# A change to a kernel

A Trainium2 kernel in raw Bass. Each change is traced through the code before it is run; then its result is given, and at the end why.

## The inputs

The reference program's inputs, by name, type and shape:

~~~text
x: float32 [2, 1024, 256]
ctx_1024: float32 [2, 77, 256]
g_xattn: float32 [2]
g_ffn: float32 [2]
L0_xattn_W: float32 [256, 256]
L0_xattn_b: float32 [256]
L0_ffn_ln1_g: float32 [256]
L0_ffn_ln1_b: float32 [256]
L0_ffn_w1: float32 [1024, 256]
L0_ffn_b1: float32 [1024]
L0_ffn_ln2_g: float32 [1024]
L0_ffn_ln2_b: float32 [1024]
L0_ffn_w2: float32 [256, 1024]
L0_ffn_b2: float32 [256]
L1_xattn_Wk1: float32 [256, 256]
L1_xattn_Wq1: float32 [256, 256]
L1_xattn_Wv1: float32 [256, 256]
L1_xattn_Wk2: float32 [256, 256]
L1_xattn_Wq2: float32 [256, 256]
L1_xattn_Wv2: float32 [256, 256]
L1_xattn_W1: float32 [256, 256]
L1_xattn_b1: float32 [256]
L1_xattn_W2: float32 [256, 256]
L1_xattn_b2: float32 [256]
L1_xattn_gamma: float32 [256]
L1_xattn_beta: float32 [256]
L1_ffn_Wg: float32 [256, 8]
L1_ffn_bg: float32 [8]
L1_ffn_W1: float32 [8, 256, 1024]
L1_ffn_b1: float32 [8, 1024]
L1_ffn_W2: float32 [8, 1024, 256]
L1_ffn_b2: float32 [8, 256]
~~~

## The kernel

This version passes the check below. Parts that the changes do not touch are left out, as marked.

~~~python
from contextlib import ExitStack
import concourse.bass as bass
from concourse import mybir
F32 = mybir.dt.float32
BF16 = mybir.dt.bfloat16
I32 = mybir.dt.int32
U32 = mybir.dt.uint32
ALU = mybir.AluOpType
ACT = mybir.ActivationFunctionType
X = mybir.AxisListType.X
P = 128
MAGIC = 1.5 * 2.0 ** 23
# ... lines 13 to 20 left out
):
    B, S, D = x.shape
    C = ctx_in.shape[1]
    H = w1.shape[0]
    E = Wg.shape[1]
    DC, HC = D // P, H // P
    NT = B * S // P
    TB = S // P
    G = 4
    GB = TB // G
    NG = NT // G
    DV = D + C
    K = 2
    SLOTS = B * S * K
    TILES = (SLOTS + E * (P - 1)) // P
    U = 3
    TURN = 2 * U
    assert D == 256 and S == 1024 and H == 1024 and TILES % U == 0 and TB == GB * G
    EW = 2 * DC * H + 2 * HC * D
# ... lines 40 to 45 stand in the diff
    out_tiles = out.rearrange("b (t p) d -> p (b t) d", p=P)
    with ExitStack() as stack:
        def sem(name):
            return stack.enter_context(nc.semaphore(name))
        def keep(name, shape, dt=F32):
            return stack.enter_context(nc.sbuf_tensor(name, shape, dt))
        ps = stack.enter_context(nc.psum_tensor("ps", [P, 8, 512], F32))
        def bank(k):
            return ps[:, k, :]
        def bank16(k):
            return ps[:, k, :].bitcast(BF16)
        res = keep("res", [P, NT, D])
        EWS = keep("EWS", [P, E, EW], BF16)
# ... lines 59 to 71 left out
        e2b_s = keep("e2b_s", [E, D])
        zero_col = keep("zero_col", [P, 1])
        def expert_w1(e, part):
            return EWS[:, e, part * DC * H:(part + 1) * DC * H].rearrange("p (c h) -> p c h", c=DC)
        def expert_w2(e, part):
            base = 2 * DC * H + part * HC * D
# ... lines 78 to 86 left out
        def carve(sizes, place=spare):
            at, views = 0, []
            for n in sizes:
                views.append(place[:, at:at + n])
                at += n
            assert at <= place.shape[1]
            return views
        early3 = ExitStack()
        stack.enter_context(early3)
        def sb3(name, shape, dt=F32):
            return early3.enter_context(nc.sbuf_tensor(name, shape, dt))
# ... lines 98 to 107 left out
        def sb12(name, shape, dt=F32):
            return st12.enter_context(nc.sbuf_tensor(name, shape, dt))
# ... lines 110 to 133 left out
        def sb1(name, shape, dt=F32):
            return s1.enter_context(nc.sbuf_tensor(name, shape, dt))
# ... lines 136 to 149 left out
        s1.close()
        y2_v, v2_v, _, g2_v, bb2_v, b1_v = carve([2 * H, 2 * H, NG * G * D + NG * DC * G * P - 4 * H, H, H, H])
# ... lines 152 to 154 left out
        s2 = ExitStack()
        def sb2(name, shape, dt=F32):
            return s2.enter_context(nc.sbuf_tensor(name, shape, dt))
# ... lines 158 to 165 left out
        vmax = sb2("vmax", [P, 2])
        sx2 = sb2("sx2", [P, 2])
        outscale = sb2("outscale", [P, 2])
# ... lines 169 to 176 stand in the diff
        Pr, PT = P_v, PT_v
        ffT = first_v.rearrange("p (g c s) -> p g c s", g=GB, c=DC)
        preT = then_v.rearrange("p (g c s) -> p g c s", g=GB, c=DC)
        split3 = then_v.bitcast(BF16).rearrange("p (g j n) -> p g j n", g=GB, j=G)
        s3 = ExitStack()
        def sb3o(name, shape, dt=F32):
            return s3.enter_context(nc.sbuf_tensor(name, shape, dt))
        VP = sb3o("VP", [P, TB, DV])
        acc = sb3o("acc", [P, B, GB, G, D])
        s2raw = sb3o("s2raw", [P, B, GB, G, C])
        negmax = sb3o("negmax", [P, TB])
        rowsum = sb3o("rowsum", [P, TB])
        rowinv = sb3o("rowinv", [P, TB])
# ... lines 190 to 192 left out
        s3.close()
        early3.close()
        s5 = ExitStack()
        def sb5(name, shape, dt=F32):
            return s5.enter_context(nc.sbuf_tensor(name, shape, dt))
        NTK = NT * K
        weight = sb5("weight", [P, NT, K])
# ... lines 200 to 246 stand in the diff
        both = EWS[:, 0, :].bitcast(F32).rearrange("p (g j k d) -> p g j k d", g=2, j=G, k=K)
        stage_done, waited_alone = sem("stage_done"), sem("waited_alone")
# ... lines 249 to 251 left out
        block_in = [sem("block_in0"), sem("block_in1")]
        block_high, block_split = sem("block_high"), sem("block_split")
# ... lines 254 to 267 left out
        c_scores, c_max, c_exp, c_pT_psum, c_pT, c_att, c_acc = (sem(n) for n in (
            "c_scores", "c_max", "c_exp", "c_pT_psum", "c_pT", "c_att", "c_acc"))
# ... lines 270 to 273 left out
        d_pre, d_hT, d_norm3, d_relu, d_n4, d_hi, d_lo, d_n4T, d_stored = (sem(n) for n in (
            "d_pre", "d_hT", "d_norm3", "d_relu", "d_n4", "d_hi", "d_lo", "d_n4T", "d_stored"))
# ... lines 276 to 278 left out
        r_shift, r_combine, r_cT_psum, r_cT, r_b2, r_b2_in = (sem(n) for n in (
            "r_shift", "r_combine", "r_cT_psum", "r_cT", "r_b2", "r_b2_in"))
# ... lines 281 to 287 left out
        def wait_alone(eng, s, n):
            eng.wait_ge(s, n)
            eng.sem_inc(waited_alone, 1)
# ... lines 291 to 297 stand in the diff
                self.full = [sem(f"{name}_full{k}") for k in range(size)]
                self.read = [sem(f"{name}_read{k}") for k in range(size)]
# ... lines 300 to 305 left out
            def bank(self, *which):
                return bank(self.first + self.use(*which) % self.size)
# ... lines 308 to 312 left out
            def fill(self, eng, *which):
# ... lines 314 to 316 left out
                return self.bank(*which), self.full[n % self.size]
        a_ring = Ring("a_ring", 0, 6, (("hT", 2), ("scores", 1), ("pT", 1), ("att", 2), ("qT", 1)), NG)
        d_ring = Ring("d_ring", 5, 3, (("pT", 1), ("att", 2), ("nT", 2), ("pre", 2), ("ff", 2), ("n4T", 2),
                                       ("logits", 1)), GB)
        def cols(ap, n):
# ... lines 322 to 327 stand in the diff
        def _(sp):
            def vec(dst, src, s):
                sp.dma_start(dst, src.partition_broadcast(P)).then_inc(s, 16)
            def mat(dst, src, s):
                sp.dma_start(dst, src.rearrange("(c p) n -> p c n", p=P)).then_inc(s, 16)
            def group_in(g):
                sp.dma_start(res[:, G * g:G * (g + 1), :], x_tiles[:, G * g:G * (g + 1), :]).then_inc(in_x[g], 16)
            group_in(0)
            sp.dma_start(ctx_s, ctx_in.rearrange("b c d -> c b d")).then_inc(in_first, 16)
# ... lines 337 to 349 left out
            sp.dma_start(bias_rows[0:E * HC, :], e1b.rearrange("e (m p) -> (e m) p", p=P)).then_inc(in_w, 16)
            sp.dma_start(bias_rows[E * HC:E * HC + DC, :], f1b.rearrange("(c p) -> c p", p=P)).then_inc(in_w, 16)
# ... lines 352 to 354 left out
            for dst, src in ((F1_s, F1), (F2_s, F2), (Wg_s, Wg)):
                mat(dst[:], src, in_late)
# ... lines 357 to 363 stand in the diff
                else:
                    f0 = (k - EBLK // 2) * (HC // 2) * P
                    sp.dma_start(stage_in[:, s, :].rearrange("p (m d) -> p m d", m=HC // 2),
# ... lines 367 to 398 stand in the diff
                             choice_rows[g * G * P * K:(g + 1) * G * P * K, :].rearrange(
                                 "(j p k) d -> p j (k d)", p=P, k=K)).then_inc(z_in[g], 16)
            for g in range(2, NT // G):
                sp.wait_ge(z_sum, g - 1)
                sp.dma_start(both[:, g % 2, :, :, :].rearrange("p j k d -> p j (k d)"),
                             choice_rows[g * G * P * K:(g + 1) * G * P * K, :].rearrange(
                                 "(j p k) d -> p j (k d)", p=P, k=K)).then_inc(z_in[g % 2], 16)
            for g in range(NT // G):
                sp.wait_ge(z_sum, g + 1)
                sp.dma_start(out_tiles[:, g * G:(g + 1) * G, :], res[:, g * G:(g + 1) * G, :]).then_inc(z_out, 16)
            sp.wait_ge(z_out, 16 * (NT // G))
        @block.gpsimd
        def _(pool):
# ... lines 412 to 419 left out
            pool.affine_select(out=ident[:], in_=ident[:], compare_op=ALU.not_equal, fill=1.0,
                               base=0, pattern=[[-1, P]], channel_multiplier=1)
            pool.affine_select(out=ident16[:], in_=ident16[:], compare_op=ALU.not_equal, fill=1.0,
                               base=0, pattern=[[-1, P]], channel_multiplier=1)
            pool.affine_select(out=causal[:], in_=causal[:], compare_op=ALU.is_ge, fill=MASKED,
                               base=0, pattern=[[-1, P]], channel_multiplier=1)
            pool.drain().then_inc(const_made, 1)
            def rsqrt(dst, var, a, c, half, done):
# ... lines 428 to 436 stand in the diff
                rsqrt(rstd[:, g, :], moments[:, g, :, 1], a, c, minus_half[:], a_rstd)
            def a_add_b2(g):
                pool.wait_ge(a_centred, g + 1)
                r = res[:, G * g:G * (g + 1), :]
# ... lines 441 to 447 left out
            for n, w_s in enumerate((w1_s, w2_s)):
# ... lines 449 to 459 left out
            stage_end(pool, END_1)
# ... lines 461 to 463 left out
            def stage2_tile(t, u, following, e, k):
                wait_alone(pool, f_scaled, t + 1)
# ... lines 466 to 472 stand in the diff
                for k in range(EBLK):
                    stage2_tile(EBLK * e + k, k % 2, True, e, k)
            for k in range(EBLK):
# ... lines 476 to 481 stand in the diff
            def d_rsqrt(b, g, n):
                pool.wait_ge(d_moments[g], 4 * b + n + 1)
                rsqrt(rstd[:, GB + g, :], moments[:, GB + g, :, 1], 1.0, L1_EPS if n < 3 else LN_EPS,
                      minus_half[:], d_rstd[g])
# ... lines 486 to 489 left out
            for b in range(B + 1):
                if b < B:
                    for g in range(GB):
# ... lines 493 to 508 stand in the diff
            pool.iota(iota_e[:], pattern=[[1, E]], base=0, channel_multiplier=0,
                      allow_small_or_imprecise_dtypes=True)
            pool.iota(iota_p[:], pattern=[[1, P]], base=0, channel_multiplier=0,
# ... lines 512 to 518 stand in the diff
            pool.drain()
# ... lines 520 to 529 stand in the diff
                    out=rows_in[:, u, :], out_offset=None, in_=split_rows,
                    in_offset=bass.IndirectOffsetOnAxis(ap=src_now[:, u:u + 1], axis=0)).then_inc(m_rows[u], 16)
            def scatter(j, u, before):
                wait_alone(pool, m_y, j + 1)
                if before is not None:
                    wait_alone(pool, m_out[(u - 1) % U], before)
# ... lines 536 to 542 left out
            with pool.Fori(0, TILES // U - 2) as i:
# ... lines 544 to 546 left out
            for j in range(TILES - 2 * U + 1, TILES):
                if j + U < TILES:
                    gather(j + U, j % U)
                scatter(j, j % U, 16 * ((j - 1) // U + 1))
            for u in range(U):
                pool.wait_ge(m_out[u], 16 * (TILES // U))
# ... lines 553 to 560 stand in the diff
                3: lambda at: (act.activation(tqT[:].rearrange("p b c k -> p (b c k)"), at[:, 0:DC * B * C], ACT.Copy),),
                4: lambda at: (act.activation(w_sum, at[:, 0:2], ACT.Copy),),
                9: lambda at: (act.activation(expert_b1[:], at[:, 0:E * HC], ACT.Copy),
                               act.activation(f1b_s[:], at[:, E * HC:E * HC + DC], ACT.Copy)),
                10: lambda at: (act.activation(K2T.rearrange("p c k -> p (c k)"), at[:, 0:DC * B * C], ACT.Copy),),
                11: lambda at: (act.activation(V2[:].rearrange("p b d -> p (b d)"), at[0:C, :], ACT.Copy),),
                12: lambda at: (act.activation(M1[:].rearrange("p c d -> p (c d)"), at, ACT.Copy),),
                13: lambda at: (act.activation(A2.rearrange("p c k -> p (c k)"), at[:, 0:DC * B * C], ACT.Copy,
                                               scale=float(C) ** -0.5),),
            }
            def su_copy(n):
                act.wait_ge(su_psum, n + 1)
                at = bank(6 + n % 2)
                if n in su_to:
                    su_to[n](at)
                elif n in SU_TRANSPOSED:
                    act.activation(raw[SU_TRANSPOSED[n] + "T"].rearrange("p c d -> p (c d)"), at, ACT.Copy)
                elif n == 14:
                    for b in range(B):
                        act.activation(WVA[:, b, :, D:DV], at[:, 0:DC * B * C].rearrange(
                            "p (c b k) -> p c b k", c=DC, b=B)[:, :, b, :], ACT.Copy)
                        act.activation(WVA[:, b, :, 0:D], raw["Wv1"], ACT.Copy)
                elif n < 17:
                    act.activation(T1[:, n - 15, :], bank16(6 + n % 2), ACT.Copy)
                else:
                    m = 4 * (n - 17)
                    act.activation(T2[:, m:m + 4, :].rearrange("p m d -> p (m d)"), bank16(6 + n % 2), ACT.Copy)
# ... lines 588 to 618 left out
            for g in range(NG):
                act.wait_ge(a_total, g + 1)
                for h in range(2):
                    a_ring.wait(act, 0, g, "att", h)
                    for j in (2 * h, 2 * h + 1):
                        last = act.activation(h1[:, g, j, :],
                                              a_ring.bank(0, g, "att", h)[:, (j % 2) * D:(j % 2 + 1) * D],
# ... lines 626 to 630 left out
            for n, (w_s, t_s) in enumerate(((w1_s, t1_s), (w2_s, t2_s))):
# ... lines 632 to 638 left out
            stage_end(act, END_1)
            def gelu(t, u):
                act.wait_ge(f_hidden, t + 1)
                act.activation(y2[:, u, :], ps[:, 2 * u:2 * u + 2, :].rearrange("p a n -> p (a n)"),
# ... lines 643 to 648 left out
            def stage2_tile(t, u, ahead, e, k):
                if ahead >= 2:
                    square(t + 2, u)
# ... lines 652 to 658 stand in the diff
            gelu(1, 1)
            square(0, 0)
# ... lines 661 to 663 left out
            with act.Fori(0, NT // EBLK - 1) as e:
                for k in range(EBLK):
                    stage2_tile(EBLK * e + k, k % 2, 3, e, k)
            for k in range(EBLK):
                t = NT - EBLK + k
                stage2_tile(t, k % 2, NT - 1 - t, NT // EBLK - 1, k)
            stage_end(act, END_2)
            def c_copy_nT(b, g):
                act.wait_ge(c_nT_psum, GB * b + g + 1)
                for c in range(DC):
                    last = act.activation(nT[:, c, g * 512:(g + 1) * 512], bank(DC * g + c), ACT.Copy)
                last.then_inc(c_nT, 1)
            def c_copy_qm(b, k):
                o, g = k % DC, k // DC
                act.wait_ge(c_qm_psum, DC * GB * b + k + 1)
                act.activation(QmT[:, o, g * 512:(g + 1) * 512], bank((4 + k) % 5), ACT.Copy,
                               scale=float(S) ** -0.5).then_inc(c_qm, 1)
            def c_copy_vp(b, i):
                act.wait_ge(c_vp_psum, TB * b + i + 1)
                act.activation(VP[:, i, :], bank((8 + i) % 5)[:, 0:DV], ACT.Copy).then_inc(c_vp, 1)
            def c_tile(b, i):
                L = (i + 1) * P
                act.wait_ge(c_max, TB * b + i + 1)
                if i:
                    act.wait_ge(c_pT_psum, TB * b + i)
                act.activation(Pr[:, 0:L], ps[:, 0:2, :].rearrange("p a n -> p (a n)")[:, 0:L], ACT.Exp,
                               bias=negmax[:, i:i + 1], accum_out=rowsum[:, i:i + 1]).then_inc(c_exp, 1)
                act.wait_ge(c_pT_psum, TB * b + i + 1)
                act.activation(PT[:, 0:L], ps[:, 2:4, :].rearrange("p a n -> p (a n)")[:, 0:L],
                               ACT.Copy).then_inc(c_pT, 1)
# ... lines 694 to 706 left out
            def d_copy_nT(b, g):
                d_copy(b, g, "nT", lambda c: ffT[:, g, c, :], DC, d_nT)
            def d_copy_pre(b, g):
                if b:
                    act.wait_ge(d_stored, 16 * GB * b)
# ... lines 712 to 714 left out
            def d_relu_norm3(b, g):
                act.wait_ge(d_norm3, GB * b + g + 1)
                act.activation(acc[:, b, g, :, :], acc[:, b, g, :, :], ACT.Relu).then_inc(d_relu, 1)
            def d_high(b, g):
                act.wait_ge(d_n4, GB * b + g + 1)
                act.activation(split3[:, g, :, 0:D], acc[:, b, g, :, :], ACT.Copy).then_inc(d_hi, 1)
            for b in range(B):
# ... lines 722 to 734 left out
                c_copy_qm(b, 3)
                for i in range(TB):
# ... lines 737 to 743 stand in the diff
                    if i < 2:
                        d_copy_nT(y, i)
                    elif i == 2:
                        d_copy_pre(y, 0)
                    elif i == 3:
                        d_copy_pre(y, 1)
                    elif i == 5:
                        d_relu_norm3(y, 0)
                    elif i == 6:
                        d_relu_norm3(y, 1)
                    elif i == 7:
                        d_high(y, 0)
                        d_high(y, 1)
# ... lines 757 to 772 stand in the diff
                    last = act.activation(hid[:, v, m * P:(m + 1) * P],
                                          bank(2 + 2 * v + m // 4)[:, (m % 4) * P:(m % 4 + 1) * P],
# ... lines 775 to 779 left out
            with act.Fori(0, TILES // TURN) as i:
                for q in range(TURN):
                    hidden(TURN * i + q, q % 2, expert_of(TURN * i + q))
            for j in range(TILES // TURN * TURN, TILES):
                hidden(j, j % 2, expert_of(j))
            stage_end(act, END_5)
        @block.vector
        def _(dve):
# ... lines 788 to 799 left out
            def res_tile(g):
                return lambda j: res[:, G * g + j, :]
# ... lines 802 to 866 left out
            stage_end(dve, END_1)
# ... lines 868 to 872 left out
            def finish(t, u):
                dve.wait_ge(f_y, t + 1)
                r = res[:, bass.ds(t, 1), :].rearrange("p o d -> p (o d)")
                dve.scalar_tensor_tensor(r, bank(6 + u)[:, 0:D], outscale[:, u:u + 1], r, ALU.mult, ALU.add)
# ... lines 877 to 887 left out
            def hidden_row(t, u, ahead, reused, before):
                if ahead >= 1:
                    start_row(t + 1, 1 - u, ahead - 1)
                v = v2[:, u, :]
                dve.drain()
                dve.wait_ge(f_rstd, t + 1)
# ... lines 894 to 899 stand in the diff
                dve.tensor_scalar(vmax[:, u:u + 1], vmax[:, u:u + 1], 1e-5, 1.0 / 127.0, ALU.max, ALU.mult)
                dve.drain()
                dve.reciprocal(sx2[:, u:u + 1], vmax[:, u:u + 1])
                dve.tensor_scalar(outscale[:, u:u + 1], vmax[:, u:u + 1], wscale[:, 1:2], gates[:, 2:3],
# ... lines 904 to 911 stand in the diff
            dve.drain()
# ... lines 913 to 923 stand in the diff
            def c_moments_of(b, g):
                group_moments(lambda j: res[:, TB * b + G * g + j, :], g, c_moments)
            def c_normalise(b, g):
                dve.wait_ge(c_rstd, GB * b + g + 1)
                normalise(lambda j: n3[:, G * g + j, :], lambda j: res[:, TB * b + G * g + j, :], g)
                dve.drain().then_inc(c_n, 1)
            def c_attended(b, i):
                g, j = i // G, i % G
                dve.wait_ge(c_att, TB * b + i + 1)
                dve.reciprocal(rowinv[:, i:i + 1], rowsum[:, i:i + 1])
                dve.drain()
                o = bank(4)
                dve.scalar_tensor_tensor(acc[:, b, g, j, :], o[:, 0:D], rowinv[:, i:i + 1], n3[:, i, :],
                                         ALU.mult, ALU.add)
                dve.tensor_scalar(s2raw[:, b, g, j, :], o[:, D:DV], rowinv[:, i:i + 1], None, ALU.mult
                                  ).then_inc(c_acc, 1)
            def c_tile(b, i):
                L = (i + 1) * P
                dve.wait_ge(c_scores, TB * b + i + 1)
                dve.tensor_reduce(negmax[:, i:i + 1], ps[:, 0:2, :].rearrange("p a n -> p (a n)")[:, 0:L],
# ... lines 944 to 946 left out
            def d_shift_scores(b, g):
# ... lines 948 to 950 left out
                dve.tensor_tensor(s2raw[:, b, g, :, :], s2raw[:, b, g, :, :], cols(top3[:, g, :], C),
# ... lines 952 to 1012 left out
            def d_low(b, g):
                dve.wait_ge(d_hi, GB * b + g + 1)
                dve.tensor_tensor(split3[:, g, :, D:2 * D], acc[:, b, g, :, :], split3[:, g, :, 0:D],
                                  ALU.subtract).then_inc(d_lo, 1)
# ... lines 1017 to 1074 left out
            dve.tensor_tensor(pe_exp[:], logits[:], cols(gsum[:], E), ALU.subtract).then_inc(r_shift, 1)
# ... lines 1076 to 1093 left out
            dve.tensor_tensor(count[:], onehot[:, :, 0, :], onehot[:, :, 1, :], ALU.add).then_inc(r_count, 1)
# ... lines 1095 to 1100 left out
            dve.tensor_tensor(combine[:], picked[:, :, 0, :], picked[:, :, 1, :], ALU.add).then_inc(r_combine, 1)
# ... lines 1102 to 1120 left out
            while shift < E:
                dve.tensor_copy(eend[:, 1 - a2, 0:shift], eend[:, a2, 0:shift])
                dve.tensor_tensor(eend[:, 1 - a2, shift:E], eend[:, a2, shift:E], eend[:, a2, 0:E - shift], ALU.add)
                dve.drain()
                a2, shift = 1 - a2, 2 * shift
            ends = eend[:, a2, :]
            dve.tensor_tensor(ended[:], cols(iota_j[:], E), ends.unsqueeze(1).to_broadcast([P, TILES, E]),
                              ALU.is_ge)
            dve.tensor_tensor(etiles[:], ends, etiles[:], ALU.subtract)
            dve.drain()
            dve.tensor_reduce(tile_expert_f[:], ended[:], X, ALU.add)
            dve.tensor_tensor(prefix[:], upto, count_total(ps, NT, E), ALU.subtract)
            dve.drain()
            dve.tensor_scalar(tile_expert[:], tile_expert_f[:], E - 1.0, None, ALU.min)
            dve.tensor_tensor(prefix[:], bank(0)[:, 0:NT * E].rearrange("p (t e) -> p t e", t=NT), prefix[:],
                              ALU.add)
            dve.drain().then_inc(r_expert, 1)
            dve.scalar_tensor_tensor(prefix[:], etiles[:].unsqueeze(1).to_broadcast([P, NT, E]), float(P),
                                     prefix[:], ALU.mult, ALU.add)
            dve.drain()
            dve.tensor_tensor(picked[:], onehot[:], prefix[:].unsqueeze(2).to_broadcast([P, NT, K, E]), ALU.mult)
            dve.drain()
            dve.tensor_reduce(place[:], picked[:], X, ALU.add)
            dve.drain()
            dve.tensor_scalar(place_hi[:], place[:], 1.0 / P, -0.5 + 0.5 / P, ALU.mult, ALU.add)
            dve.drain()
            dve.tensor_scalar(place_hi[:], place_hi[:], MAGIC, -MAGIC, ALU.add, ALU.add)
            dve.drain()
            dve.scalar_tensor_tensor(place_lo[:], place_hi[:], -float(P), place[:], ALU.mult, ALU.add)
            hi_flat = place_hi[:].rearrange("p t k -> p (t k)")
# ... lines 1151 to 1159 stand in the diff
                    dve.wait_ge(r_hot_used, q - 1)
                dve.tensor_tensor(hot_lo[:, q % 2, :, :], iota_p[:].unsqueeze(1).to_broadcast([P, 8, P]),
                                  cols(lo_flat[:, 8 * q:8 * q + 8], P), ALU.is_equal).then_inc(r_hot, 1)
# ... lines 1163 to 1168 stand in the diff
            dve.tensor_tensor(dst_f[:], dst_f[:], code[:], ALU.add)
            dve.tensor_scalar(src_f[:], src_f[:], MAGIC, -MAGIC, ALU.add, ALU.add)
            dve.drain()
# ... lines 1172 to 1189 stand in the diff
                                bank16(6 * (j[1] % 2))[:, 0:4 * P]).then_inc(m_xT, 1)
            def name_rows(j):
                dve.tensor_copy(src_now[:, j[1] % U:j[1] % U + 1], src_row[:, bass.ds(j[0], 1)]).then_inc(m_src, 1)
            def split_hidden(j):
# ... lines 1194 to 1197 left out
                dve.tensor_copy(hi, hid[:, v, :])
                dve.drain()
                dve.tensor_tensor(lo, hid[:, v, :], hi, ALU.subtract).then_inc(m_hid16, 1)
            def take_y(j, stored):
# ... lines 1202 to 1204 left out
                    dve.wait_ge(m_out[u], 16 * stored)
                dve.tensor_copy(dst_now[:, u:u + 1], dst_row[:, bass.ds(j[0], 1)])
# ... lines 1207 to 1212 stand in the diff
                if j:
                    take_y((j - 1, j - 1), (j - 1) // U or None)
# ... lines 1215 to 1217 left out
            with dve.Fori(1, TILES // TURN - 1) as i:
# ... lines 1219 to 1224 left out
            for j in range((TILES // TURN - 1) * TURN, TILES):
                take_y((j - 1, j - 1), (j - 1) // U)
                if j + 2 < TILES:
                    take_xT((j + 2, j + 2))
                if j + U < TILES:
                    name_rows((j + U, j + U))
                split_hidden((j, j))
            take_y((TILES - 1, TILES - 1), (TILES - 1) // U)
            stage_end(dve, END_5)
            for g in range(NT // G):
                dve.wait_ge(z_in[g % 2], 16 * (g // 2 + 1))
                for k in range(K):
                    for j in range(G):
                        t = G * g + j
                        dve.scalar_tensor_tensor(res[:, t, :], both[:, g % 2, j, k, :], weight[:, t, k:k + 1],
                                                 res[:, t, :], ALU.mult, ALU.add)
# ... lines 1241 to 1243 left out
        def _(pe):
# ... lines 1245 to 1415 left out
            def c_queries(b, g):
                pe.wait_ge(c_nT, GB * b + g + 1)
                if b and g == 0:
                    pe.wait_ge(c_acc, TB * b)
# ... lines 1420 to 1422 left out
            def c_values(b, i):
                if 1 <= i <= 4:
                    pe.wait_ge(c_qm, DC * GB * b + i)
                elif i > 4:
                    pe.wait_ge(c_vp, TB * b + i - 4)
# ... lines 1428 to 1441 left out
            def c_tile(b, i):
                pe.wait_ge(c_exp, TB * b + i + 1)
# ... lines 1444 to 1449 left out
                pe.wait_ge(c_pT, TB * b + i + 1)
                if i:
                    pe.wait_ge(c_acc, TB * b + i)
# ... lines 1453 to 1502 left out
            for b in range(B):
# ... lines 1504 to 1517 left out
                pe.wait_ge(c_vp, TB * (b + 1))
                c_score(b, 0)
                for i in range(TB):
# ... lines 1521 to 1525 left out
                    elif i == 2:
                        d_first(y, 0)
                        d_first(y, 1)
                    elif i == 3:
                        d_second(y, 0)
                    elif i == 4:
# ... lines 1532 to 1537 left out
            for part in (d_probsT, d_attention, d_norm2T, d_first, d_second, d_norm4T, d_gate_logits):
                for g in range(GB):
                    part(B - 1, g)
            stage_end(pe, END_3)
            pe.wait_ge(r_const, 1)
            pe.wait_ge(r_count, 1)
            flat_count = count[:].rearrange("p t e -> p (t e)")
            pe.matmul(bank(0)[:, 0:NT * E], strictly_lower[:], flat_count, start=True, stop=True)
            pe.matmul(bank(1)[:, 0:NT * E], ones5[:], flat_count, start=True, stop=True).then_inc(r_prefix, 1)
            pe.wait_ge(r_combine, 1)
# ... lines 1548 to 1571 stand in the diff
                for n in range(2 * DC):
                    last = pe.transpose(bank16(6 * (j[1] % 2))[:, n * P:(n + 1) * P],
# ... lines 1574 to 1577 left out
            def first_product(j, e):
# ... lines 1579 to 1581 left out
                for m in range(HC):
                    dst = bank(2 + 2 * v + m // 4)[:, (m % 4) * P:(m % 4 + 1) * P]
                    terms = [(w(c, m), xT[:, u, a, c, :]) for c in range(DC) for w, a in ((hi, 0), (hi, 1), (lo, 0))]
                    for n, (lhsT, rhs) in enumerate(terms):
                        last = pe.matmul(dst, lhsT, rhs, start=(n == 0), stop=(n == len(terms) - 1))
                last.then_inc(m_hid_psum, 1)
            def second_product(j, e):
# ... lines 1589 to 1592 left out
                for n, (lhsT, rhs) in enumerate(terms):
                    last = pe.matmul(bank(1)[:, 0:D], lhsT, rhs, start=(n == 0), stop=(n == len(terms) - 1))
                last.then_inc(m_y_psum, 1)
            def step(j0, q, turn, e_now):
                e_next = expert_of((j0 + 1, q + 1))
                if turn is not None:
                    tile_in((j0 + 2, q + 2), turn)
                first_product((j0 + 1, q + 1), e_next)
# ... lines 1601 to 1606 stand in the diff
            with pe.Fori(0, TILES // TURN) as i:
                e = expert_of((TURN * i, 0))
                for q in range(TURN):
                    e = step(TURN * i + q, q, 2 * i + (q + 2) // U, e)
            rest = TILES // TURN * TURN
            e = expert_of((rest, rest))
            for j in range(rest, TILES - 1):
                e = step(j, j, (j + 2) // U if j + 2 < TILES else None, e)
            second_product((TILES - 1, TILES - 1), e)
            stage_end(pe, END_5)
def count_total(ps, NT, E):
    return ps[:, 1, 0:NT * E].rearrange("p (t e) -> p t e", t=NT)
# ... lines 1619 to 1621 left out
def expert_w1_at(EWS, e, part, DC, H):
    flat = EWS[:].rearrange("p e n -> p (e n)")
    return lambda c, m: flat[:, bass.ds(e * EWS.shape[2] + part * DC * H + c * H + m * P, P)]
def expert_w2_at(EWS, e, part, DC, H, HC, D):
    flat = EWS[:].rearrange("p e n -> p (e n)")
    return lambda m: flat[:, bass.ds(e * EWS.shape[2] + 2 * DC * H + part * HC * D + m * D, D)]
# ... lines 1628 to 1644 left out
    for i, (shape, dtype) in enumerate(_OUTS):
# ... lines 1646 to 1651 left out
~~~

## The check

Each version is built for the chip and then run in the instruction-level simulator with its race detector on. The run must end, and the outputs must be finite and agree with the reference within bounds. A version can fail by a data race, a semaphore race, a deadlock, NaN or inf, wrong values, a read of memory that it has not written, or a refusal by the build. The simulator fills memory that was never written with NaN and refuses most reads of bytes that still belong to an earlier tile. The race detector takes semaphore waits and drains, with what follows from them, as order. Queue order serves between TensorE's matmuls and transposes, except in the row-tile case below; on another engine it does not order a compute instruction's write after an earlier compute instruction's read, whatever the distance. It also counts as data races, when nothing orders them, two engines on one PSUM bank and 32-partition quadrant, reads included; two matmuls from different row tiles of one tiling mode into one bank and quadrant; and two Pool instructions in which different Q7 cores both read or both write the same 16 partitions, the cores being counted from each operand's start partition. A wait on an engine's compute instruction covers its earlier compute instructions. Most reads of SBUF or PSUM bytes last written under another tensor's name are refused, padding included.

## Change 1, to the kernel above

~~~diff
--- before.py
+++ after.py
@@ -40,6 +40,7 @@
     BLK = 1024
     EBLK = EW // 2 // BLK
     EARLY = 5
+    ORDER = list(range(EARLY)) + list(range(EARLY + 1, E)) + [EARLY]
     split_rows = nc.dram_tensor("split_rows", (B * S, 2 * D), BF16, kind="Internal").ap()
     choice_rows = nc.dram_tensor("choice_rows", (SLOTS + P, D), F32, kind="Internal").ap()
     x_tiles = x.rearrange("b (t p) d -> p (b t) d", p=P)
@@ -169,8 +170,9 @@
         square_out = sb2("square_out", [P, 2, H], BF16)
         s2.close()
         st12.close()
-        nT_v, QmT_v, n_v, P_v, PT_v, first_v, then_v = carve(
-            [DC * S, DC * S, TB * D, S, S, GB * DC * G * P, GB * DC * G * P])
+        first_v, then_v, nT_v, QmT_v, n_v, P_v, PT_v = carve(
+            [GB * DC * G * P, GB * DC * G * P, DC * S, DC * S, TB * D, S, S])
+        assert 2 * GB * DC * G * P <= EW // 2
         nT = nT_v.rearrange("p (c s) -> p c s", c=DC)
         QmT = QmT_v.rearrange("p (c s) -> p c s", c=DC)
         n3 = n_v.rearrange("p (t d) -> p t d", t=TB)
@@ -200,47 +202,45 @@
         src_row = sb5("src_row", [P, TILES], I32)
         dst_row = sb5("dst_row", [P, TILES], I32)
         tile_expert = sb5("tile_expert", [P, TILES], I32)
-        s4 = ExitStack()
-        def sb4(name, shape, dt=F32):
-            return s4.enter_context(nc.sbuf_tensor(name, shape, dt))
-        pe_exp = sb4("pe_exp", [P, NT, E])
-        gsum = sb4("gsum", [P, NT])
-        gtop = sb4("gtop", [P, NT, 8])
-        gidx = sb4("gidx", [P, NT, 8], U32)
-        gidx_f = sb4("gidx_f", [P, NT, K])
-        onehot = sb4("onehot", [P, NT, K, E])
-        count = sb4("count", [P, NT, E])
-        tiles_upto = sb4("tiles_upto", [P, 2, NT, E])
-        denom = sb4("denom", [P, NT])
-        combine = sb4("combine", [P, NT, E])
-        combineT = sb4("combineT", [E, NT, P])
-        strictly_lower = sb4("strictly_lower", [P, P])
-        ones5 = sb4("ones5", [P, P])
-        iota_e = sb4("iota_e", [P, E])
-        iota_p = sb4("iota_p", [P, P])
-        iota_j = sb4("iota_j", [P, TILES])
-        token_code = sb4("token_code", [P, NT, K])
-        etiles = sb4("etiles", [P, E])
-        eend = sb4("eend", [P, 2, E])
-        prefix = sb4("prefix", [P, NT, E])
-        place = sb4("place", [P, NT, K])
-        picked = sb4("picked", [P, NT, K, E])
-        place_hi = sb4("place_hi", [P, NT, K])
-        place_lo = sb4("place_lo", [P, NT, K])
-        hot_lo = sb4("hot_lo", [P, 2, 8, P])
-        hot_hi = sb4("hot_hi", [P, NTK, TILES])
-        code = sb4("code", [P, TILES])
-        pad_row = sb4("pad_row", [P, 1])
-        src_f = sb4("src_f", [P, TILES])
-        dst_f = sb4("dst_f", [P, TILES])
-        ended = sb4("ended", [P, TILES, E])
-        tile_expert_f = sb4("tile_expert_f", [P, TILES])
-        s4.close()
+        pe_exp = sb5("pe_exp", [P, NT, E])
+        gsum = sb5("gsum", [P, NT])
+        gtop = sb5("gtop", [P, NT, 8])
+        gidx = sb5("gidx", [P, NT, 8], U32)
+        gidx_f = sb5("gidx_f", [P, NT, K])
+        onehot = sb5("onehot", [P, NT, K, E])
+        count = sb5("count", [P, NT, E])
+        tiles_upto = sb5("tiles_upto", [P, 2, NT, E])
+        denom = sb5("denom", [P, NT])
+        combine = sb5("combine", [P, NT, E])
+        combineT = sb5("combineT", [E, NT, P])
+        strictly_lower = sb5("strictly_lower", [P, P])
+        ones5 = sb5("ones5", [P, P])
+        iota_e = sb5("iota_e", [P, E])
+        iota_p = sb5("iota_p", [P, P])
+        iota_j = sb5("iota_j", [P, TILES])
+        code_in = sb5("code_in", [P, NT, K])
+        code_tile = sb5("code_tile", [P, NT, K])
+        etiles = sb5("etiles", [P, E])
+        eend = sb5("eend", [P, 2, E])
+        prefix = sb5("prefix", [P, NT, E])
+        place = sb5("place", [P, NT, K])
+        picked = sb5("picked", [P, NT, K, E])
+        place_hi = sb5("place_hi", [P, NT, K])
+        place_lo = sb5("place_lo", [P, NT, K])
+        hot_hi = sb5("hot_hi", [P, NTK, TILES], BF16)
+        coded = sb5("coded", [P, NTK, 2, TILES], BF16)
+        code = sb5("code", [P, TILES])
+        pad_row = sb5("pad_row", [P, 1])
+        src_f = sb5("src_f", [P, TILES])
+        dst_f = sb5("dst_f", [P, TILES])
+        ended = sb5("ended", [P, TILES, E])
+        tile_expert_f = sb5("tile_expert_f", [P, TILES])
         src_now = sb5("src_now", [P, U], I32)
         dst_now = sb5("dst_now", [P, U], I32)
         rows_in = sb5("rows_in", [P, U, 2 * D], BF16)
         xT = sb5("xT", [P, U, 2, DC, P], BF16)
         hid = sb5("hid", [P, 2, HC * P])
+        hot_lo = hid[:, 0, :].bitcast(BF16).rearrange("p (u k n) -> p u k n", u=2, k=8)
         hid16 = sb5("hid16", [P, 2, 2, HC, P], BF16)
         rows_out = sb5("rows_out", [P, U, D])
         s5.close()
@@ -291,7 +291,7 @@
         def stage_end(eng, n):
             eng.drain().then_inc(stage_done, 1)
             wait_alone(eng, stage_done, 5 * n)
-        END_1, END_2, END_3, END_4, END_5 = 1, 2, 3, 4, 5
+        END_1, END_2, END_3, END_5 = 1, 2, 3, 4
         class Ring:
             def __init__(self, name, first, size, steps, groups):
                 self.first, self.size, self.steps, self.groups = first, size, steps, groups
@@ -322,6 +322,8 @@
             return ap.unsqueeze(len(ap.shape)).to_broadcast(list(ap.shape) + [n])
         def rows4(ap):
             return ap.unsqueeze(1).to_broadcast([P, G, ap.shape[-1]])
+        B2_BANKS = (4, 6, 0, 4)
+        LATE = (E - 1 - EARLY) * EBLK
         SU_TRANSPOSED = {1: "W", 5: "Wq1", 6: "Wk1", 7: "Wq2", 8: "Wv1"}
         block = stack.enter_context(nc.Block())
         @block.sync
@@ -357,7 +359,7 @@
             sp.dma_start(e2b_s[:], e2b).then_inc(in_late, 16)
             for dst, src in ((f2b_s, f2b), (gamma_s, gamma), (beta_s, beta), (bg_s, bg)):
                 vec(dst[:], src, in_late)
-            def load_block(e, k):
+            def load_block(n, e, k):
                 s = k % 2
                 if k < EBLK // 2:
                     sp.dma_start(stage_in[:, s, :], E1[e, k * P:(k + 1) * P, :]).then_inc(block_in[s], 16)
@@ -367,32 +369,41 @@
                                  E2[e, f0:f0 + HC // 2 * P, :].rearrange("(m p) d -> p m d", p=P)
                                  ).then_inc(block_in[s], 16)
             sp.wait_ge(su_tern, 2)
-            load_block(0, 0)
-            load_block(0, 1)
+            load_block(0, 0, 0)
+            load_block(0, 0, 1)
             stage_end(sp, END_1)
             for k in range(2, EBLK):
                 sp.wait_ge(block_split, k - 1)
-                load_block(0, k)
+                load_block(0, 0, k)
             with sp.Fori(1, NT // EBLK) as e:
                 for k in range(EBLK):
                     wait_alone(sp, block_split, EBLK * e + k - 1)
-                    load_block(e, k)
+                    load_block(e, e, k)
             stage_end(sp, END_2)
+            def load_next(n, k):
+                sp.wait_ge(block_split, EBLK * n + k - 1)
+                load_block(n, ORDER[n], k)
+            def store_split(b, g):
+                sp.wait_ge(d_lo, GB * b + g + 1)
+                sp.dma_start(split_rows[(TB * b + G * g) * P:(TB * b + G * (g + 1)) * P, :].rearrange(
+                    "(j p) n -> p j n", p=P), split3[:, g, :, :]).then_inc(d_stored, 16)
             for k in range(EBLK):
-                sp.wait_ge(block_split, EBLK * (EARLY - 1) + k - 1)
-                load_block(EARLY - 1, k)
+                load_next(EARLY - 1, k)
+            load_next(EARLY, 0)
+            load_next(EARLY, 1)
             for b in range(B):
                 for g in range(GB):
-                    sp.wait_ge(d_lo, GB * b + g + 1)
-                    sp.dma_start(split_rows[(TB * b + G * g) * P:(TB * b + G * (g + 1)) * P, :].rearrange(
-                        "(j p) n -> p j n", p=P), split3[:, g, :, :]).then_inc(d_stored, 16)
+                    store_split(b, g)
+                if b == B - 2:
+                    for n in range(EARLY, E - 1):
+                        for k in range(2 if n == EARLY else 0, EBLK):
+                            load_next(n, k)
+                    load_next(E - 1, 0)
+                    load_next(E - 1, 1)
             sp.wait_ge(d_stored, 16 * GB * B)
             stage_end(sp, END_3)
-            with sp.Fori(EARLY, E) as e:
-                for k in range(EBLK):
-                    wait_alone(sp, block_split, EBLK * e + k - 1)
-                    load_block(e, k)
-            stage_end(sp, END_4)
+            for k in range(2, EBLK):
+                load_next(E - 1, k)
             stage_end(sp, END_5)
             for g in range(2):
                 sp.dma_start(both[:, g, :, :, :].rearrange("p j k d -> p j (k d)"),
@@ -428,9 +439,9 @@
                 pool.tensor_scalar(dst, var, a, c, ALU.mult, ALU.add)
                 pool.drain()
                 pool.tensor_tensor(dst, dst, half, ALU.pow).then_inc(done, 1)
-            def split_block(e, k):
+            def split_block(n, e, k):
                 hi, lo = block_parts(e, k)
-                pool.wait_ge(block_high, EBLK * e + k + 1)
+                pool.wait_ge(block_high, EBLK * n + k + 1)
                 pool.tensor_tensor(lo, stage_in[:, k % 2, :], hi, ALU.subtract).then_inc(block_split, 1)
             def a_rsqrt(g, a, c, n):
                 pool.wait_ge(a_moments, NG * n + g + 1)
@@ -466,7 +477,7 @@
                 pool.tensor_scalar(q2[:, u, :], v2[:, u, :], -MAGIC, 1.0, ALU.add, ALU.mult).then_inc(f_q, 1)
                 if following:
                     hidden_rstd(t + 2, u)
-                split_block(e, k)
+                split_block(e, e, k)
             hidden_rstd(0, 0)
             hidden_rstd(1, 1)
             with pool.Fori(0, NT // EBLK - 1) as e:
@@ -476,6 +487,10 @@
                 t = NT - EBLK + k
                 stage2_tile(t, k % 2, t + 2 < NT, NT // EBLK - 1, k)
             stage_end(pool, END_2)
+            def split_late(first, end):
+                for at in range(first, end):
+                    n = EARLY + at // EBLK
+                    split_block(n, ORDER[n], at % EBLK)
             def c_rsqrt(b, g):
                 pool.wait_ge(c_moments, GB * b + g + 1)
                 rsqrt(rstd[:, g, :], moments[:, g, :, 1], 1.0, LN_EPS, minus_half[:], c_rstd)
@@ -493,16 +508,27 @@
                         c_rsqrt(b, g)
                 if b == 0:
                     for k in range(EBLK):
-                        split_block(EARLY - 1, k)
+                        split_block(EARLY - 1, EARLY - 1, k)
                 else:
-                    for n in range(2):
-                        for g in range(GB):
-                            d_rsqrt(b - 1, g, n)
+                    last_turn = b == B
+                    for g in range(GB):
+                        d_rsqrt(b - 1, g, 0)
+                    if last_turn:
+                        split_late(0, 2)
+                    d_rsqrt(b - 1, 0, 1)
+                    if last_turn:
+                        split_late(2, 4)
+                    d_rsqrt(b - 1, 1, 1)
+                    if last_turn:
+                        split_late(4, 5)
                     for g in range(GB):
                         add_bias(b - 1, g)
+                    if last_turn:
+                        split_late(5, 7)
                     for n in range(2, 4):
                         for g in range(GB):
                             d_rsqrt(b - 1, g, n)
+            split_late(7, LATE)
             stage_end(pool, END_3)
             pool.memset(strictly_lower[:], 1.0)
             pool.memset(ones5[:], 1.0)
@@ -512,7 +538,9 @@
                       allow_small_or_imprecise_dtypes=True)
             pool.iota(iota_j[:], pattern=[[1, TILES]], base=0, channel_multiplier=0,
                       allow_small_or_imprecise_dtypes=True)
-            pool.iota(token_code[:], pattern=[[K * P, NT], [1, K]], base=1, channel_multiplier=K,
+            pool.iota(code_in[:], pattern=[[0, NT], [1, K]], base=1, channel_multiplier=K,
+                      allow_small_or_imprecise_dtypes=True)
+            pool.iota(code_tile[:], pattern=[[K * P, NT], [0, K]], base=0, channel_multiplier=0,
                       allow_small_or_imprecise_dtypes=True)
             pool.iota(pad_row[:], pattern=[[0, 1]], base=SLOTS + 1, channel_multiplier=1,
                       allow_small_or_imprecise_dtypes=True)
@@ -520,10 +548,8 @@
             pool.affine_select(out=strictly_lower[:], in_=strictly_lower[:], compare_op=ALU.is_gt, fill=0.0,
                                base=0, pattern=[[1, P]], channel_multiplier=-1)
             pool.drain().then_inc(r_const, 1)
-            with pool.Fori(EARLY, E) as e:
-                for k in range(EBLK):
-                    split_block(e, k)
-            stage_end(pool, END_4)
+            for k in range(EBLK):
+                split_block(E - 1, ORDER[E - 1], k)
             def gather(j, u):
                 wait_alone(pool, m_src, j + 1)
                 pool.indirect_dma_start(
@@ -553,8 +579,8 @@
             stage_end(pool, END_5)
         @block.scalar
         def _(act):
-            def high_block(e, k):
-                act.wait_ge(block_in[k % 2], 16 * ((EBLK // 2) * e + k // 2 + 1))
+            def high_block(n, e, k):
+                act.wait_ge(block_in[k % 2], 16 * ((EBLK // 2) * n + k // 2 + 1))
                 act.activation(block_parts(e, k)[0], stage_in[:, k % 2, :], ACT.Copy).then_inc(block_high, 1)
             su_to = {
                 0: lambda at: (act.activation(ctxT.rearrange("p c b k -> p (c b k)"), at[:, 0:DC * B * C], ACT.Copy),),
@@ -652,7 +678,7 @@
                 act.wait_ge(f_qT_psum, t + 1)
                 act.activation(q2T[:, u, :, :].rearrange("p m n -> p (m n)"), bank16(4 + u),
                                ACT.Copy).then_inc(f_qT, 1)
-                high_block(e, k)
+                high_block(e, e, k)
                 if ahead >= 3:
                     gelu(t + 3, 1 - u)
             gelu(0, 0)
@@ -737,7 +763,7 @@
                     c_copy_vp(b, i)
                 for i in range(TB):
                     if y < 0 and i % 2:
-                        high_block(EARLY - 1, i // 2)
+                        high_block(EARLY - 1, EARLY - 1, i // 2)
                     c_tile(b, i)
                     if y < 0:
                         continue
@@ -757,16 +783,28 @@
                 if y >= 0:
                     d_copy_n4T(y, 0)
                     d_copy_n4T(y, 1)
+            def high_late(first, end):
+                for at in range(first, end):
+                    n = EARLY + at // EBLK
+                    high_block(n, ORDER[n], at % EBLK)
             for part in (d_exponential, d_copy_pT, d_copy_nT, d_copy_pre, d_relu_norm3, d_high, d_copy_n4T):
+                if part == d_copy_nT:
+                    act.wait_ge(c_acc, TB * B)
+                    high_late(0, 6)
+                elif part == d_relu_norm3:
+                    high_late(6, LATE)
                 for g in range(GB):
                     part(B - 1, g)
             stage_end(act, END_3)
             act.wait_ge(r_shift, 1)
             act.activation(pe_exp[:], pe_exp[:], ACT.Exp).then_inc(r_exp, 1)
-            with act.Fori(EARLY, E) as e:
-                for k in range(EBLK):
-                    high_block(e, k)
-            stage_end(act, END_4)
+            act.wait_ge(r_cT_psum, 1)
+            for n in range(NT // 4):
+                last = act.activation(combineT[:, 4 * n:4 * n + 4, :].rearrange("e t p -> e (t p)"),
+                                      ps[0:E, 4 + n, :], ACT.Copy)
+            last.then_inc(r_cT, 1)
+            for k in range(EBLK):
+                high_block(E - 1, ORDER[E - 1], k)
             def hidden(j, v, e):
                 act.wait_ge(m_hid_psum, j + 1)
                 for m in range(HC):
@@ -894,6 +932,8 @@
                 dve.scalar_tensor_tensor(v, v, rstd2[:, u:u + 1], ln2_b_s, ALU.mult, ALU.add)
                 if ahead >= 1:
                     centre(t + 1, 1 - u, reused)
+                if before:
+                    finish(t - 2, u)
                 dve.drain()
                 dve.tensor_reduce(vmax[:, u:u + 1], v, X, ALU.max, apply_absolute_value=True)
                 dve.drain()
@@ -904,8 +944,6 @@
                                   ALU.mult, ALU.mult)
                 dve.drain()
                 dve.tensor_scalar(v, v, sx2[:, u:u + 1], MAGIC, ALU.mult, ALU.add).then_inc(f_scaled, 1)
-                if before:
-                    finish(t - 1, 1 - u)
             make_diag(0, 0)
             make_diag(1, 1)
             start_row(0, 0, 2)
@@ -913,11 +951,13 @@
             centre(0, 0, False)
             dve.drain()
             hidden_row(0, 0, 3, False, False)
-            with dve.Fori(0, (NT - G) // 2) as i:
+            hidden_row(1, 1, 3, True, False)
+            with dve.Fori(1, (NT - G) // 2) as i:
+                hidden_row(2 * i, 0, 3, True, True)
                 hidden_row(2 * i + 1, 1, 3, True, True)
-                hidden_row(2 * i + 2, 0, 3, True, True)
-            for t in range(NT - G + 1, NT):
+            for t in range(NT - G, NT):
                 hidden_row(t, t % 2, NT - 1 - t, True, True)
+            finish(NT - 2, 0)
             finish(NT - 1, 1)
             stage_end(dve, END_2)
             dve.wait_ge(in_late, 16 * 8)
@@ -1151,9 +1191,9 @@
             dve.tensor_tensor(hot_hi[:], iota_j[:].unsqueeze(1).to_broadcast([P, NTK, TILES]),
                               cols(hi_flat, TILES), ALU.is_equal)
             dve.drain()
-            dve.tensor_tensor(hot_hi[:], hot_hi[:], cols(token_code[:].rearrange("p t k -> p (t k)"), TILES),
-                              ALU.mult)
-            dve.drain()
+            for a, part in enumerate((code_in, code_tile)):
+                dve.tensor_tensor(coded[:, :, a, :], hot_hi[:], cols(part[:].rearrange("p t k -> p (t k)"), TILES),
+                                  ALU.mult)
             lo_flat = place_lo[:].rearrange("p t k -> p (t k)")
             for q in range(NTK // 8):
                 if q >= 2:
@@ -1163,6 +1203,8 @@
             dve.wait_ge(r_code, 1)
             dve.tensor_copy(code[:], bank(2)[:, 0:TILES])
             dve.drain()
+            dve.tensor_tensor(code[:], bank(2)[:, TILES:2 * TILES], code[:], ALU.add)
+            dve.drain()
             dve.tensor_scalar(dst_f[:], code[:], 0.0, pad_row[:, 0:1], ALU.is_equal, ALU.mult)
             dve.tensor_scalar(src_f[:], code[:], 0.5, -0.75, ALU.mult, ALU.add)
             dve.drain()
@@ -1172,18 +1214,6 @@
             dve.tensor_scalar(dst_row[:], dst_f[:], -1.0, None, ALU.add)
             dve.tensor_scalar(src_row[:], src_f[:], 0.0, None, ALU.max)
             dve.drain()
-            dve.wait_ge(r_cT_psum, 1)
-            for t in range(NT):
-                dve.tensor_copy(combineT[:, t, :], ps[0:E, 4 + t // 4, (t % 4) * P:(t % 4 + 1) * P])
-            dve.drain().then_inc(r_cT, 1)
-            for n in range(NT // 4):
-                dve.wait_ge(r_b2, n + 1)
-                for h in range(2):
-                    t = 4 * n + 2 * h
-                    r = res[:, t:t + 2, :].rearrange("p j d -> p (j d)")
-                    last = dve.tensor_tensor(r, bank(2 * (n % 2) + h), r, ALU.add)
-                last.then_inc(r_b2_in, 1)
-            stage_end(dve, END_4)
             def take_xT(j):
                 dve.wait_ge(m_xT_psum, j[0] + 1)
                 dve.tensor_copy(xT[:, j[1] % U, :, :, :].rearrange("p a c n -> p (a c n)"),
@@ -1207,6 +1237,13 @@
                 dve.tensor_copy(rows_out[:, u, :], bank(1)[:, 0:D]).then_inc(m_y, 1)
             for j in range(U):
                 name_rows((j, j))
+            for n in range(NT // 4):
+                dve.wait_ge(r_b2, n + 1)
+                for h in range(2):
+                    t = 4 * n + 2 * h
+                    r = res[:, t:t + 2, :].rearrange("p j d -> p (j d)")
+                    last = dve.tensor_tensor(r, bank(B2_BANKS[n] + h), r, ALU.add)
+                last.then_inc(r_b2_in, 1)
             take_xT((0, 0))
             take_xT((1, 1))
             for j in range(TURN):
@@ -1548,24 +1585,27 @@
             for t in range(NT):
                 last = pe.transpose(ps[0:E, 4 + t // 4, (t % 4) * P:(t % 4 + 1) * P], combine[:, t, :], ident[:])
             last.then_inc(r_cT_psum, 1)
+            pe.wait_ge(r_cT, 1)
+            def second_biases(n):
+                for j in range(4):
+                    last = pe.matmul(bank(B2_BANKS[n] + j // 2)[:, (j % 2) * D:(j % 2 + 1) * D],
+                                     combineT[:, 4 * n + j, :], e2b_s[:], start=True, stop=True)
+                last.then_inc(r_b2, 1)
+            second_biases(0)
+            second_biases(1)
             for q in range(NTK // 8):
                 pe.wait_ge(r_hot, q + 1)
                 for k in range(8):
                     n = 8 * q + k
-                    last = pe.matmul(bank(2)[:, 0:TILES], hot_lo[:, q % 2, k, :], hot_hi[:, n, :],
+                    last = pe.matmul(bank(2)[:, 0:2 * TILES], hot_lo[:, q % 2, k, :],
+                                     coded[:, n, :, :].rearrange("p a j -> p (a j)"),
                                      start=(n == 0), stop=(n == NTK - 1))
                 last.then_inc(r_hot_used, 1)
                 if q == NTK // 8 - 1:
                     pe.drain().then_inc(r_code, 1)
-            pe.wait_ge(r_cT, 1)
-            for n in range(NT // 4):
-                if n >= 2:
-                    pe.wait_ge(r_b2_in, n - 1)
-                for j in range(4):
-                    last = pe.matmul(bank(2 * (n % 2) + j // 2)[:, (j % 2) * D:(j % 2 + 1) * D],
-                                     combineT[:, 4 * n + j, :], e2b_s[:], start=True, stop=True)
-                last.then_inc(r_b2, 1)
-            stage_end(pe, END_4)
+            second_biases(2)
+            pe.wait_ge(r_b2_in, 1)
+            second_biases(3)
             def tile_in(j, turn):
                 u = j[1] % U
                 pe.wait_ge(m_rows[u], 16 * (turn + 1))
@@ -1601,6 +1641,8 @@
                 second_product((j0, q), e_now)
                 return e_next
             pe.wait_ge(r_expert, 1)
+            pe.wait_ge(r_b2_in, 4)
+            pe.wait_ge(block_split, E * EBLK)
             tile_in((0, 0), 0)
             tile_in((1, 1), 0)
             first_product((0, 0), expert_of((0, 0)))
~~~

### Trace

1. The diff, hunk by hunk.
- `ORDER` = [0,1,2,3,4,6,7,5] for E = 8: expert 5 is loaded last.
- The `carve` of `spare` puts `first_v`, `then_v` first; a new assert.
- Stage-4 tensors move to `s5` and stay allocated; `hot_hi`, `coded` are bf16; `hot_lo` becomes a view of `hid[:, 0, :]`.
- The END_4 barrier goes; `END_5` = 4.
- `B2_BANKS` = (4, 6, 0, 4); `LATE`.
- SP: `load_next`, `store_split`; late blocks load inside stage 3.
- Pool: `split_late` among the rsqrts; `code_in`, `code_tile`.
- ACT: `high_late`; ACT takes over the `combineT` copy from banks 4 to 7.
- DVE: `finish(t - 2, u)` moves up; `coded`; a second read of bank 2; the bias adds move behind `name_rows`.
- PE: `second_biases`; code matmul in bf16; waits on `r_b2_in` 4 and `block_split`.

2. Sizes. EW = 4096 + 4096 = 8192, EBLK = 4, GB = 2. `ps[0:E, 4 + n, :]` for n < NT // 4 and `r_b2_in` 4 give NT = 16, B = 2, NTK = 32. E is taken as 8: TILES = (4096 + 1016) // 128 = 39, divisible by 3. LATE = 8. Block numbers: 16 to 19 expert 4, 20 to 27 experts 6 and 7, 28 to 31 expert 5.

3. Block pipeline: can it close a cycle in stage 3? B − 2 = 0, so SP loads 16 to 21, stores batch 0 (`d_lo` 1, 2), loads 22 to 29, stores batch 1. Load of block m waits `block_split` ≥ m − 1. ACT `high_late(0, 6)` copies 20 to 25 before `d_copy_nT`; block 25 needs split 23. Pool: `d_rsqrt(1, g, 0)`, split 20, 21, `d_rsqrt(1, 0, 1)`, split 22, 23. ACT thus needs Pool past `d_rsqrt(1, 0, 1)`, whose moments must not need `d_copy_nT`. By the ring order (att, nT, pre) the second rsqrt would precede the nT transposes, but the DVE lines 952 to 1012 are left out. `high_late(6, 8)` needs splits 24, 25; split 25 stands behind `add_bias`, left out, and ahead of rsqrt 2. Loads 28, 29 need splits 26, 27, made by `split_late(5, 7)` and `split_late(7, 8)` before `stage_end`. No printed cycle.

4. `block_in[s]` sharing. Block m waits for 16·(m // 2 + 1); the next load on that slot waits for split m, which follows high m. One DMA per semaphore is in flight, so the count is exact.

5. Do the late blocks overwrite live views of `spare`? The definition of `spare` is left out; the assert implies that it starts at expert 5. `first_v` and `then_v` take 2·2048 = 4096 fp32 = EW // 2, exactly expert 5. `nT`, `QmT` fill expert 6, `n3`, `Pr`, `PT` expert 7. ACT writes the high parts after `act.wait_ge(c_acc, TB * B)` = 16, which follows the last DVE read of `n3`, and through `c_att` the PE reads of `PT`, `nT`, `QmT`. Pool's low parts follow `block_high`. Expert 5 is written after END_3, and SP has waited on `d_stored`. The same wait chain covers ACT's own writes of `nT`, `QmT`, `Pr` and `PT`.

6. `stage_in` at END_3. Loads 28, 29 may be in flight across the barrier, and blocks 30, 31 land after it, while `s5` tensors are being written. In the passing code `stage_in` was loaded in stage 4 beside the `s4` tensors; now the stage-5 tensors are live as well and `s5` is larger. Its allocation is left out, so neither overlap nor the space total can be formed. Growth is roughly 20 KiB of stage-5 tensors on top of stage 4, less 8 KiB of `hot_lo`.

7. DVE `finish(t - 2, u)`. It reads `outscale[:, u]` of tile t − 2; the overwrite for tile t comes after `dve.drain()`. Bank 6 + u is rewritten by PE for tile t only after `f_scaled` t + 1, which follows the drain; any further wait is left out. Coverage: the loop i = 1 to 5 runs tiles 2 to 11 and finishes 0 to 9, tiles 12 to 15 finish 10 to 13, then 14 and 15 explicitly. Every tile is finished once.

8. Codes in bf16. `code_in` = 2p + k + 1 ≤ 256, exact. `code_tile` = 256·t, t ≤ 15, exact. The sum equals the old `token_code`. The matmul has 78 columns of bank 2, both operands bf16. `hot_lo` holds 2048 bf16 = 2·8·128. `coded` follows a drain after `hot_hi`, and `r_hot` is raised by a later DVE instruction, which covers it. `hid[:, 0]` is rewritten by ACT after `m_hid_psum`, raised by PE after the code matmuls.

9. Banks 4 to 7. PE transposes, `r_cT_psum`, ACT copies, `r_cT`, then `second_biases(0)` into 4, 5 and (1) into 6, 7. (3) into 4, 5 waits `r_b2_in` 1. (2) writes banks 0, 1, whose DVE reads precede `r_hot` 1 behind drains. `tile_in` and `first_product` wait `r_b2_in` 4. DVE's reads of bank 2 precede that increment, so `first_product` into banks 2, 3 is ordered. `name_rows` follows a drain after `src_row`.

10. What went with END_4? It ordered `tile_expert` (written by DVE, signalled by `r_expert`) and `d_stored` before stage 5. PE keeps `pe.wait_ge(r_expert, 1)`. The gather reads `split_rows` behind END_3. ACT's loop runs `hidden(TURN * i + q, q % 2, expert_of(TURN * i + q))`: the argument is evaluated before `hidden`'s `act.wait_ge(m_hid_psum, j + 1)`, so a load of `tile_expert` by ACT stands ahead of that wait.

11. What has ACT observed before trip 0? `r_shift`; `r_cT_psum`, which carries PE's waits on `r_count` and `r_combine`; `block_in` of blocks 28 to 31, which carries `block_split`. The printed `r_combine` increment (line 1100) precedes the write `dve.tensor_scalar(tile_expert[:], ...)` near line 1134. None of these follows that write. The diff adds no `r_expert` wait on ACT. Lines 775 to 779, which hold ACT's `expert_of` and whatever precedes the loop, are left out; that PE already had such a wait despite END_4 leaves room for one on ACT. From the printed lines the first read of `tile_expert[0]` on ACT has lost its only order.

12. Weighing. Steps 4, 8 and 9 close on printed lines. Steps 3, 5, 6 and 7 rest partly on omitted code, with a space refusal or stale read possible but not shown. Step 11 shows an ACT read of `tile_expert` whose ordering barrier is removed with no printed replacement. ACT has four copies and four blocks to pass while DVE runs a long chain of drains, so the read may come before or after the write: before, it meets bytes of an earlier tensor; after, an unordered read. The blocks wait on DMA and on Pool's slow splits, which favours the later arrival, so a data race is the forecast, unless the omitted lines hold the wait.

Verdict before the run: it fails with a data race (chance of passing: 50 in 100).

### Result

The version passed the check.

## Why change 1 passed

A near version failed with a data race:

~~~text
RaceCondition: Single-core race (core 0)
READ(EWS) without proper synchronization with prior op WRITE(EWS) which is Pool instruction #174, but this READ is only synchronized with Pool instructions through #173.
Prior Instruction I-555 :  PL TensorTensor wait:S[block_high]>=31 out=[dt.bfloat16@EWS_set+47104:[[65536, 128], [1, 1024]]] in=[dt.float32@stage_in_set:[[2048, 128], [1, 1024]], dt.bfloat16@EWS_set+45056:[[65536, 128], [1, 1024]]] op=AluOpType.subtract  update:S[block_split]++1
[cut]
~~~

From that version to this one:

~~~diff
--- before.py
+++ after.py
@@ -1643,4 +1643,5 @@
             pe.wait_ge(r_expert, 1)
             pe.wait_ge(r_b2_in, 4)
+            pe.wait_ge(block_split, E * EBLK)
             tile_in((0, 0), 0)
             tile_in((1, 1), 0)
~~~

The exposed place is the expert weight store `EWS`. Before the change, `stage_end(pool, END_4)` and `stage_end(pe, END_4)` put every `split_block` ahead of the expert matmuls. That barrier is gone, and Pool now splits blocks 28 to 31 (expert `ORDER[E - 1]` = 5) after END_3, while TensorE goes on to `first_product` and `second_product`, which read `EWS` at an expert chosen at run time. The check's rule decides: only semaphore waits and drains, with what follows from them, order two engines.

`pe.wait_ge(block_split, E * EBLK)` supplies the order: 32 increments mean that Pool's last subtract has finished, and each split waited on `block_high`, so ScalarE's high parts are covered too.

The near version lacks that line. Its message names I-555, which waits `block_high` ≥ 31 = 4·7 + 2 + 1, so n = 7, k = 2, block 30. It writes `EWS_set+47104` = 5·8192 + 6144, the low part of expert 5's w2, 1024 elements. The reader is cut from the message; it is likely a matmul of `second_product`. It is ordered only through Pool #173, likely the split of block 29, and likely by way of ScalarE: `hidden` follows `high_block` of block 31, whose load waited for `block_split` ≥ 30. The near version was not run on a chip.

The trace in hindsight. Step 12's forecast went wrong; it rests on step 11: "From the printed lines the first read of `tile_expert[0]` on ACT has lost its only order." That holds for the printed lines alone; the lines just ahead of that loop are left out. The printed `pe.wait_ge(r_expert, 1)` stood beside END_4 in the passing kernel, so `r_expert` existed for such readers; the step noted this, yet step 12 forecast a race on unseen code. The run reported none; an omitted wait on ScalarE is likely.

Step 10, "What went with END_4?", listed `tile_expert` and `d_stored` but missed `EWS`. The removed `pool.Fori(EARLY, E)` of `split_block` before `stage_end(pool, END_4)` shows that dependency, and `pe.wait_ge(block_split, E * EBLK)` closes it; only step 1 named that wait. END_3, not END_4, already ordered `d_stored`. Step 6's saving of 8 KiB omits `hot_hi` and `coded`, which grow from 4992 to 7488 bytes. Its "roughly 20 KiB of stage-5 tensors" is also too low: `src_now` to `rows_out` take 25,624 bytes per partition, about 25 KiB. Step 11's line 1100 for the `r_combine` increment is line 1101.

To carry over. When a change removes an all-engine barrier, list every buffer written before it and read or written after it, late weight splits included, every buffer read before it and written after it, and every PSUM bank used on both sides of it, and match each to a wait or drain that the diff adds or keeps. Where a reader's preceding lines are not printed, leave that pair open rather than forecast a race from it.
